# A change to a kernel

A Trainium2 kernel in raw Bass. Each change is traced through the code before it is run; then its result is given, and at the end why.

## The inputs

From the reference program:

~~~python
kernel_name = 'mk_xattn_ffn_d1_seqx_r8_15c625'
~~~

The reference program's inputs, by name, type and shape:

~~~text
x: float32 [64, 128, 128]
ctx_1024: float32 [64, 120, 128]
mask_BxS2_bf0: bool [64, 120]
L0_xattn_wq: float32 [128, 128]
L0_xattn_bq: float32 [128]
L0_xattn_wk: float32 [128, 128]
L0_xattn_bk: float32 [128]
L0_xattn_wv: float32 [128, 128]
L0_xattn_bv: float32 [128]
L0_xattn_wo: float32 [128, 128]
L0_xattn_bo: float32 [128]
L0_ffn_gate_w: float32 [128, 8]
L0_ffn_bias: float32 [8]
L0_ffn_up_w: float32 [8, 128, 512]
L0_ffn_up_b: float32 [8, 512]
L0_ffn_down_w: float32 [8, 512, 128]
L0_ffn_down_b: float32 [8, 128]
L0_ffn_sw_up: float32 [128, 512]
L0_ffn_sb_up: float32 [512]
L0_ffn_sw_down: float32 [512, 128]
L0_ffn_sb_down: float32 [128]
~~~

## The kernel

This version passes the check below. Parts that the changes do not touch are left out, as marked.

~~~python
from contextlib import ExitStack
import numpy as np
import concourse.bass as bass
from concourse import mybir
F32 = mybir.dt.float32
F32R = mybir.dt.float32r
BF16 = mybir.dt.bfloat16
U8 = mybir.dt.uint8
I32 = mybir.dt.int32
ALU = mybir.AluOpType
ACT = mybir.ActivationFunctionType
AX = mybir.AxisListType
NB, LQ, LK, D = 64, 128, 120, 128
NE, FF = 8, 512
GB = 4
NG = NB // GB
T = GB * LQ
TK = GB * LK
BIG = float(2.0 ** 100)
EPS = 1e-5
# ... lines 21 to 38 stand in the diff
    c[:, C_ONES:C_ONES + 128] = (m // 8 == j).astype(np.float32).reshape(-1)
    kk, qq = np.arange(128)[:, None], np.arange(128)[None, :]
    c[:, C_TRIL:C_TRIL + 128] = (kk <= qq)
    return c
class Queues:
    def __init__(self, sem):
        self.sem, self.sems, self.count = sem, {}, {}
        self.ops = {n: [] for n in ("tensor", "vector", "scalar", "gpsimd", "sync")}
    def add(self, engine, fn, wait=(), sig=None, by=1):
        token = None
        if sig is not None:
            if sig not in self.sems:
                self.sems[sig], self.count[sig] = self.sem(sig), 0
            self.count[sig] += by
            token = (sig, self.count[sig])
        self.ops[engine].append((fn, [w for w in wait if w is not None], sig, by))
        return token
    def play(self, engine, eng):
        seen = {}
        for fn, wait, sig, by in self.ops[engine]:
            for name, value in wait:
                if seen.get(name, 0) < value:
                    eng.wait_ge(self.sems[name], value)
                    seen[name] = value
            ins = fn(eng)
            if sig is not None:
                ins.then_inc(self.sems[sig], by)
# ... lines 66 to 71 stand in the diff
        Q = Queues(lambda n: ctx.enter_context(nc.semaphore(n)))
        def pe(fn, wait=(), sig=None):
            return Q.add("tensor", fn, wait, sig)
        def dve(fn, wait=(), sig=None):
            return Q.add("vector", fn, wait, sig)
        def act(fn, wait=(), sig=None):
            return Q.add("scalar", fn, wait, sig)
        def pool(fn, wait=(), sig=None):
            return Q.add("gpsimd", fn, wait, sig)
# ... lines 81 to 87 stand in the diff
        trilb = sb("trilb", [128, 128], BF16)
        onesb = sb("onesb", [128, 128], BF16)
        vis = sb("vis", [128, 64], BF16)
        visi = sb("visi", [128, 16], I32)
        visu = visi[:, :].bitcast(U8)
        poison = sb("poison", [128, 64])
        pz = sb("pz", [128, 64])
        pt_ = sb("pt_", [128, 2])
        nhalf = sb("nhalf", [128, 4])
        uph = sb("uph", [128, EXPERTS, FF], F32R)
        upl = sb("upl", [128, EXPERTS, FF], F32R)
        dnh = sb("dnh", [128, EXPERTS, 4, 128], F32R)
# ... lines 100 to 113 stand in the diff
        gwh = sb("gwh", [128, 8], F32R)
        gwl = sb("gwl", [128, 8], F32R)
        gb = sb("gb", [8, 1])
        ngb = sb("ngb", [8, 1])
        xs_ = [sb(f"x{i}", [128, GB, 128]) for i in range(2)]
        x1_ = [sb(f"x1_{i}", [128, GB, 128]) for i in range(2)]
        xhat = sb("xhat", [128, GB, 128])
        xth = sb("xth", [128, T], F32R)
        xtl = sb("xtl", [128, T], F32R)
# ... lines 123 to 130 stand in the diff
        rstd = sb("rstd", [128, GB])
        st2 = sb("st2", [128, GB, 6])
        mv2 = sb("mv2", [128, GB, 2])
        ve2 = sb("ve2", [128, GB])
        rstd2 = sb("rstd2", [128, GB])
# ... lines 136 to 142 stand in the diff
        qblk_ = [sb(f"qblk{i}", [128, 4, 4, 128], F32R) for i in range(2)]
        NP = 5
        prob = [sb(f"prob{i}", [128, 512]) for i in range(NP)]
        vm_ = [sb(f"vm{i}", [128, 16, 32]) for i in range(2)]
        nm = sb("nm", [128, 16])
# ... lines 148 to 152 left out
        er = sb("er", [8, T])
        s1 = sb("s1", [128, 4, 8])
        s2 = sb("s2", [128, 4, 8])
        eq = sb("eq", [128, 4, 8])
        oh1 = sb("oh1", [128, 4, 8])
        oh2 = sb("oh2", [128, 4, 8])
        m1 = sb("m1", [128, 4])
        m2 = sb("m2", [128, 4])
# ... lines 161 to 171 stand in the diff
        ar = sb("ar", [128, 4])
        def f(ap):
            return ap.bitcast(F32)
        spare = [(i, None) for i in range(len(ATT))]
        def bank():
            i, last_read = spare.pop(0)
            return i, ATT[i], last_read
        def give(i, last_read):
            spare.append((i, last_read))
        t_con = dma(con[:, :], consts, sig="d_con")
        for dst, src in ((wv[:, :], wvT), (wo[:, :], woT), (gwf[:, :], gate_w), (gb[:, :], gbias),
# ... lines 183 to 195 stand in the diff
            prev = t_free_x.get(n - 2)
            dma(xs_[p][:, :, :], x[GB * n:GB * n + GB].rearrange("b q d -> q b d"), wait=[prev], sig=f"d_x{p}")
# ... lines 198 to 204 stand in the diff
        t_vis = dma(visi[0:LK, :], maskT, sig="d_vis")
        t_ub = dma(upb[:, 0, :], sb_upT, sig="d_fb")
        t_ub = dma(upb[:, 1:, :], up_bT.rearrange("p (e c) -> p e c", e=8), sig="d_fb")
        t_ub = dma(dnb[:, 0:1], sb_downT, sig="d_fb")
        t_ub = dma(dnb[:, 1:], down_bT, sig="d_fb")
        t_nh = pool(lambda e: e.memset(nhalf[:, :], -0.5), sig="p_nh")
        t_z = pool(lambda e: e.memset(f(kblk[:, :, :, :]), 0.0), sig="p_zk")
# ... lines 212 to 234 stand in the diff
        pe(lambda e, bk=bk: e.matmul(bk[:, 0:64], trilb[0:LK, :], vis[0:LK, :], start=True, stop=True),
           wait=[t, t_id, t_one])
        t = pe(lambda e, bk=bk: e.matmul(bk[:, 64:128], onesb[0:LK, :], vis[0:LK, :], start=True, stop=True,
                                         skip_group_check=True), sig="m_vis")
        dve(lambda e, bk=bk: e.tensor_reduce(pt_[:, 0:1], bk[:, 64:128], AX.X, ALU.add), wait=[t], sig="v_poi")
        t = dve(lambda e, bk=bk: e.tensor_scalar(pz[:, :], bk[:, 0:64], 0.0, 3e38, ALU.is_equal, ALU.mult), sig="v_poi")
        give(i, t)
        t = dve(lambda e: e.tensor_scalar(pt_[:, 1:2], pt_[:, 0:1], 0.0, None, ALU.is_gt), wait=[t], sig="v_poi")
        t = dve(lambda e: e.tensor_scalar(poison[:, :], pz[:, :], pt_[:, 1:2], 10.0, ALU.mult, ALU.mult),
                wait=[t], sig="v_poi")
        t_poison = dve(lambda e: e.tensor_tensor(pz[:, :], poison[:, :], poison[:, :], ALU.subtract),
                       wait=[t], sig="v_poi")
        stage_free = [None] * NP
        t_fw = {}
        k = 0
        for ex in range(EXPERTS):
            for what in range(2):
                s = prob[k % NP]
                if what == 0:
                    src = sw_up if ex == 0 else up_w[ex - 1]
                    dst = s[:, :]
                    h, l = uph[:, ex, :], upl[:, ex, :]
                else:
                    src = (sw_down if ex == 0 else down_w[ex - 1]).rearrange("(c p) h -> p c h", p=128)
                    dst = s[:, :].rearrange("p (c h) -> p c h", c=4)
                    h = dnh[:, ex, :, :].rearrange("p c h -> p (c h)")
                    l = dnl[:, ex, :, :].rearrange("p c h -> p (c h)")
                td = dma(dst, src, wait=[stage_free[k % NP]], sig=f"d_w{k % NP}")
                ta = act(lambda e, h=h, s=s: e.activation(h, s[:, :], ACT.Copy), wait=[td], sig="a_wh")
                tp = pool(lambda e, h=h, l=l, s=s: e.tensor_tensor(l, s[:, :], f(h), ALU.subtract),
                          wait=[ta, td], sig="p_wl")
                stage_free[k % NP] = tp
                t_fw[ex] = tp
# ... lines 268 to 274 stand in the diff
            for b in range(GB):
                t = dve(lambda e, b=b: e.bn_aggr(agg[:, b, :], stats[:, b, :]), wait=[t], sig=f"v_ag{tag}")
            return dve(lambda e: e.tensor_scalar(v[:, :], agg[:, :, 1], EPS, None, ALU.add),
                       wait=[t], sig=f"v_ve{tag}")
        def a_ln(n):
            xt = xs_[n % 2]
# ... lines 281 to 297 stand in the diff
                t = dve(lambda e, b=b: e.tensor_scalar(
                    xhat[:, b, :], xt[:, b, :], mv[:, b, 0:1], rstd[:, b:b + 1], ALU.subtract, ALU.mult),
                    wait=[S["rs", n], S.get(("xt2", n - 1))], sig="v_xh")
            S["xhat", n] = t
            S["xb", n] = pool(lambda e: e.tensor_tensor(
                xt[:, :, :], xt[:, :, :], bob[:, :].unsqueeze(1).to_broadcast([128, GB, 128]), ALU.add),
                wait=[t, t_small], sig="p_xb")
        def tr4(src, wait, sig):
            i, bk, free = bank()
            for b in range(GB):
                t = pe(lambda e, b=b: e.transpose(bk[:, 128 * b:128 * b + 128], src[:, b, :], ident),
                       wait=[*wait, free], sig=sig)
            return i, bk, t
        def split(n, i, bk, t, hi, lo, wait, tag):
            th = act(lambda e: e.activation(hi[:, :], bk[:, :], ACT.Copy), wait=[t, *wait], sig=f"a_{tag}")
            tl = dve(lambda e: e.tensor_tensor(lo[:, :], bk[:, :], f(hi[:, :]), ALU.subtract),
                     wait=[th, *wait], sig=f"v_{tag}")
            give(i, tl)
            return tl
        def a_xT(n):
            S["xT", n] = i, bk, t = tr4(xhat, [S["xhat", n], t_con], "m_xT")
# ... lines 319 to 361 stand in the diff
            tm = dve(lambda e: e.tensor_reduce(nm[:, 4 * g:4 * g + 4], bk[:, 0:480].rearrange("p (j k) -> p j k", j=4),
                                               AX.X, ALU.max, negate=True),
                     wait=[t, S.get("nm_free")], sig="v_mx")
            give(i, tm)
# ... lines 366 to 372 stand in the diff
            S["nm", n, b] = dve(lambda e: e.tensor_tensor(nm2[:, :, 1], nm[:, :], f(nmh[:, :]), ALU.subtract),
                                wait=[t, S.get("nmT_read")], sig="v_nm")
            S["nm_free"] = S["nm", n, b]
        def a_nmT(n, b):
            i, bk, free = bank()
            for g in range(4):
                t = pe(lambda e, g=g: e.transpose(bk[0:8, 128 * g:128 * g + 128],
                                                  nm2[:, 4 * g:4 * g + 4, :].rearrange("p a b -> p (a b)"), ident),
                       wait=[S["nm", n, b], free], sig="m_nT")
            S["nmT_read"] = t
            S["nmT", n, b] = i, bk, t
        def a_nmTe(n, b):
            i, bk, t = S["nmT", n, b]
            te = dve(lambda e: e.tensor_copy(nmt[:, :, :], bk[0:8, :].rearrange("p (g q) -> p g q", g=4)),
                     wait=[t, S.get("nmt_free")], sig="v_nT")
            give(i, te)
            q = (GB * n + b) % 2
            for j in range(4):
                t = dma(f(qblk_[q][32 * j + 24:32 * j + 26, :, j, :]), f(nmt[2 * j:2 * j + 2, :, :]),
# ... lines 392 to 417 stand in the diff
            s = (4 * (GB * n + b) + g) % NP
            pe(lambda e: e.matmul(bk[0:LK, :], kst[:, g, LK * b:LK * b + LK],
                                  qblk_[q][:, g, :, :].rearrange("p a b -> p (a b)"), start=True, stop=False),
               wait=[S["qb", n, b], free])
            t = pe(lambda e: e.matmul(bk[0:LK, :].rearrange("p (j k) -> p j k", j=4), maskb[:, b, :],
                                      identb[:, :].unsqueeze(1).to_broadcast([128, 4, 128]), start=False, stop=True),
# ... lines 424 to 431 stand in the diff
            S["P", n, b, g] = te
        ones32 = con[:, C_ONES:C_ONES + 128].rearrange("p (j m) -> p j m", j=4)
        def a_PV(n, b):
            i, bk, free = bank()
            vm = vm_[(GB * n + b) % 2]
            for half in range(2):
                for j in range(4):
                    for g in range(4):
                        s = (4 * (GB * n + b) + g) % NP
                        w = vm[:, 4 * g + j, :] if half == 0 else ones32[:, j, :]
                        t = pe(lambda e, g=g, j=j, s=s, w=w, half=half: e.matmul(
                            bk[32 * g:32 * g + 32, 128 * half:128 * half + 128], w,
                            prob[s][:, 128 * j:128 * j + 128], start=(j == 0), stop=(j == 3), skip_group_check=True),
                            wait=[S["P", n, b, g], S["vm", n, b], free, t_zp],
# ... lines 446 to 448 left out
            S["PVd", GB * n + b] = t
            S["PV", n, b] = i, bk, t
        def a_norm(n, b):
            i, bk, t = S["PV", n, b]
            tr = dve(lambda e: e.reciprocal(rsum[:, :], bk[:, 128:256]), wait=[t, S.get("oT")], sig="v_rs")
            to = dve(lambda e: e.tensor_tensor(oT[:, :], bk[:, 0:128], rsum[:, :], ALU.mult),
                     wait=[tr, S.get("Wo")], sig="v_oT")
            give(i, to)
            S["oT"] = to
        def a_wo(n, b):
            i, bk, free = bank()
            t = pe(lambda e: e.matmul(bk[:, 0:128], oT[:, :], wo[:, :], start=True, stop=True),
                   wait=[S["oT"], t_small, free], sig="m_wo")
            S["Wo"] = t
            S["wo", n, b] = i, bk, t
        def a_x1(n, b):
            i, bk, t = S["wo", n, b]
            xt, x1 = xs_[n % 2], x1_[n % 2]
            t = dve(lambda e: e.scalar_tensor_tensor(
                out=x1[:, b, :], in0=bk[:, 0:128], scalar=pz[:, GB * n + b:GB * n + b + 1], in1=xt[:, b, :],
                op0=ALU.add, op1=ALU.add), wait=[t, S["xb", n], t_poison, S.get(("outd", n - 2))], sig="v_x1")
            give(i, t)
# ... lines 471 to 473 left out
        def a_ln2(n):
            t = ln_a(n, x1_[n % 2], st2, mv2, ve2, [S["x1", n]], "2")
            S["rs2", n] = pool(lambda e: e.tensor_tensor(rstd2[:, :], ve2[:, :], nhalf[:, :], ALU.pow),
                               wait=[t, S.get(("xh2", n - 1))], sig="p_rs2")
        def a_xn2(n):
            x1 = x1_[n % 2]
            for b in range(GB):
                t = dve(lambda e, b=b: e.tensor_scalar(
                    xhat[:, b, :], x1[:, b, :], mv2[:, b, 0:1], rstd2[:, b:b + 1], ALU.subtract, ALU.mult),
                    wait=[S["rs2", n], S["xt1", n]], sig="v_xh2")
            S["xh2", n] = t
        def a_x2T(n):
            S["x2T", n] = i, bk, t = tr4(xhat, [S["xh2", n]], "m_x2T")
            S["xt2", n] = t
        def a_x2Ts(n):
            i, bk, t = S["x2T", n]
            S["ft", n] = split(n, i, bk, t, fth_[n % 2], ftl_[n % 2],
                               [S.get(("upd", n - 2)), S.get(("rt", n - 2))], "ft")
        def a_router(n):
            i, bk, free = bank()
            h, l = fth_[n % 2], ftl_[n % 2]
            pe(lambda e: e.matmul(bk[0:8, :], gwh[:, :], h[:, :], start=True, stop=False),
               wait=[S["ft", n], t_gw, free])
# ... lines 497 to 499 left out
            S["er", n] = act(lambda e: e.activation(er[:, :], bk[0:8, :], ACT.Exp, scale=-1.0, bias=ngb[:, 0:1]),
                             wait=[t, t_gw, S.get(("erT", n - 1))], sig="a_er")
            give(i, S["er", n])
        def a_erT(n):
            i, bk, free = bank()
            for b in range(GB):
                t = pe(lambda e, b=b: e.transpose(bk[:, 8 * b:8 * b + 8], er[:, 128 * b:128 * b + 128], ident[0:8, 0:8]),
                       wait=[S["er", n], free], sig="m_eT")
            S["erT", n] = t
            t = dve(lambda e: e.tensor_scalar(s2[:, :, :], bk[:, 0:32].rearrange("p (b e) -> p b e", b=4), 1.0, None,
                                              ALU.add), wait=[t], sig="v_top")
            give(i, t)
            S["top"] = dve(lambda e: e.reciprocal(s1[:, :, :], s2[:, :, :]), wait=[t], sig="v_top")
        prio = con[:, C_PRIO:C_PRIO + 32].rearrange("p (b e) -> p b e", b=4)
        def bc(a):
            return a[:, :].unsqueeze(2).to_broadcast([128, 4, 8])
        def first(src, m, oh):
            def step(fn):
                S["top"] = dve(fn, wait=[S["top"]], sig="v_top")
            step(lambda e: e.tensor_reduce(m[:, :], src[:, :, :], AX.X, ALU.max))
            step(lambda e: e.tensor_tensor(eq[:, :, :], src[:, :, :], bc(m), ALU.is_equal))
            step(lambda e: e.tensor_tensor(eq[:, :, :], eq[:, :, :], prio, ALU.mult))
            step(lambda e: e.tensor_reduce(pm[:, :], eq[:, :, :], AX.X, ALU.max))
            step(lambda e: e.tensor_tensor(oh[:, :, :], eq[:, :, :], bc(pm), ALU.is_equal))
        def a_top1(n):
            first(s1, m1, oh1)
            S["top"] = dve(lambda e: e.scalar_tensor_tensor(
                out=s2[:, :, :], in0=oh1[:, :, :], scalar=-4.0, in1=s1[:, :, :], op0=ALU.mult, op1=ALU.add),
                wait=[S["top"]], sig="v_top")
        def a_top2(n):
# ... lines 530 to 532 left out
            step(lambda e: e.tensor_tensor(oh1[:, :, :], oh1[:, :, :], oh2[:, :, :], ALU.add))
            step(lambda e: e.tensor_tensor(s1[:, :, :], s1[:, :, :], oh1[:, :, :], ALU.mult))
            step(lambda e: e.scalar_tensor_tensor(out=m1[:, :], in0=m1[:, :], scalar=1e-6, in1=m2[:, :],
                                                  op0=ALU.add, op1=ALU.add))
            step(lambda e: e.reciprocal(m2[:, :], m1[:, :]))
            step(lambda e: e.scalar_tensor_tensor(out=wgt[:, :, :], in0=s1[:, :, :], scalar=0.1, in1=bc(m2),
                                                  op0=ALU.mult, op1=ALU.mult), wait=[S.get("wT")])
        def a_wT(n):
            i, bk, free = bank()
            S["wT"] = t = pe(lambda e: e.transpose(bk[0:32, 0:128], wgt[:, :, :].rearrange("p b e -> p (b e)"), ident),
                             wait=[S["top"], free], sig="m_wT")
            t = dve(lambda e: e.tensor_copy(wts[:, :], bk[0:32, 0:128]), wait=[t, S.get(("wd", n - 1))], sig="v_wT")
            give(i, t)
            S["wd", n] = dma(w_dram[n % 2], wts[:, :], wait=[t, S.get(("wbl", n - 2))], sig=f"d_wd{n % 2}")
        def f_wb(n, ex):
            m = (8 * n + ex - 1) % NW
            S["wb", n, ex] = dma(
                wb_[m][:, :].rearrange("p (b q) -> p b q", b=4),
                w_dram[n % 2].rearrange("(b e) q -> e b q", b=4)[ex - 1].partition_broadcast(128),
                wait=[S["wd", n], S.get(("wbf", m))], sig=f"d_wb{m}")
            S["wbl", n] = S["wb", n, ex]
# ... lines 554 to 564 stand in the diff
                S["upd", n] = S["up", k]
# ... lines 566 to 591 stand in the diff
            if cc < 3:
                return
            q = EXPERTS * n + ex
            if ex == 0:
                S["eo", q] = dve(lambda e: e.tensor_scalar(acc[:, :], bk[:, :], dnb[:, 0:1], 0.1, ALU.add, ALU.mult),
                                 wait=[t, t_ub, S.get(("accT", n - 1))], sig="v_eo")
                S["acc"] = S["eo", q]
                return
            w = (8 * n + ex - 1) % NW
            S["eo", q] = dve(lambda e: e.scalar_tensor_tensor(
                out=eo_[q % 2][:, :], in0=bk[:, :], scalar=dnb[:, ex:ex + 1], in1=wb_[w][:, :],
                op0=ALU.add, op1=ALU.mult), wait=[t, S["wb", n, ex], S.get(("ea", q - 2))], sig="v_eo")
            S["wbf", w] = S["eo", q]
            S["ea", q] = pool(lambda e: e.tensor_tensor(acc[:, :], acc[:, :], eo_[q % 2][:, :], ALU.add),
                              wait=[S["eo", q], S["acc"]], sig="p_ac")
            S["acc"] = S["ea", q]
        def f_fin(n):
            i, bk, free = bank()
            for b in range(GB):
                t = pe(lambda e, b=b: e.transpose(bk[:, 128 * b:128 * b + 128], acc[:, 128 * b:128 * b + 128], ident),
                       wait=[S["acc"], free], sig="m_fT")
# ... lines 613 to 616 left out
            t = dve(lambda e: e.tensor_scalar(am[:, :], am[:, :], 1e-6, None, ALU.add), wait=[t], sig="v_fin")
            t = dve(lambda e: e.reciprocal(ar[:, :], am[:, :]), wait=[t], sig="v_fin")
            for b in range(GB):
                tt = dve(lambda e, b=b: e.scalar_tensor_tensor(
                    out=x1[:, b, :], in0=bk[:, 128 * b:128 * b + 128], scalar=ar[:, b:b + 1], in1=x1[:, b, :],
                    op0=ALU.mult, op1=ALU.add), wait=[t], sig="v_fin")
            give(i, tt)
            S["outd", n] = dma(out[GB * n:GB * n + GB].rearrange("b q d -> q b d"), x1[:, :, :], wait=[tt],
                               sig=f"d_out{n % 2}")
        plan = {}
        def at(slot, fn, *args):
# ... lines 628 to 686 stand in the diff
            Q.play("sync", e)
# ... lines 688 to 693 stand in the diff
        @block.vector
        def _(e):
            Q.play("vector", e)
        @block.gpsimd
        def _(e):
            Q.play("gpsimd", e)
        @block.tensor
        def _(e):
            Q.play("tensor", e)
def kernel(**inputs):
    import concourse.bacc as bacc
    from concourse.bass_utils import run_bass_kernel_spmd
    def a(name):
        return np.asarray(inputs[name])
    def c(v):
        return np.ascontiguousarray(v)
    mask = c(a("mask_BxS2_bf0")).view(np.uint8)
    arrays = {
        "x": c(a("x")),
        "ctxT": c(a("ctx_1024").transpose(2, 0, 1).reshape(D, NB * LK)),
        "mask": mask.view(np.int32),
        "maskT": c(mask.T).view(np.int32),
        "wqT": c(a("L0_xattn_wq").T),
# ... lines 717 to 724 stand in the diff
        "gbias": c(a("L0_ffn_bias").reshape(8, 1)),
        "up_w": c(a("L0_ffn_up_w")),
        "up_bT": c(a("L0_ffn_up_b").reshape(8, 4, 128).transpose(2, 0, 1).reshape(128, 32)),
        "down_w": c(a("L0_ffn_down_w")),
        "down_bT": c(a("L0_ffn_down_b").T),
        "sw_up": c(a("L0_ffn_sw_up")),
        "sb_upT": c(a("L0_ffn_sb_up").reshape(4, 128).T),
        "sw_down": c(a("L0_ffn_sw_down")),
        "sb_downT": c(a("L0_ffn_sb_down").reshape(128, 1)),
# ... lines 734 to 737 left out
    for name, v in arrays.items():
        feeds[f"in_{name}"] = v
        args.append(nc.dram_tensor(f"in_{name}", v.shape, mybir.dt.from_np(v.dtype), kind="ExternalInput").ap())
    args.append(nc.dram_tensor("out_0", (NB, LQ, D), F32, kind="ExternalOutput").ap())
# ... lines 742 to 744 left out
~~~

## The check

Each version is built for the chip and then run in the instruction-level simulator with its race detector on. The run must end, and the outputs must be finite and agree with the reference within bounds. A version can fail by a data race, a semaphore race, a deadlock, NaN or inf, wrong values, a read of memory that it has not written, or a refusal by the build. The simulator fills memory that was never written with NaN and refuses most reads of bytes that still belong to an earlier tile.

## Change 1, to the kernel above

~~~diff
--- before.py
+++ after.py
@@ -21,18 +21,18 @@
 SCALE = float(1.0 / np.sqrt(8.0))
 EXPERTS = NE + 1
 CH = EXPERTS * 4
-START = 38
-C_ID, C_CAUS, C_NMQ, C_NMK, C_KONE, C_PRIO, C_ONES, C_TRIL, C_N = 0, 128, 248, 249, 250, 251, 283, 411, 539
+C_ID, C_CAUS, C_PRIO, C_ONES, C_TRIL, C_N = 0, 128, 248, 280, 408, 536
+RG = 4
+LAG = 3
+GAP = 6
+P0 = 12
+START = P0 + 3 * GAP + 18
+HI_ON_DVE = ()
 def constants():
     c = np.zeros((128, C_N), np.float32)
     c[:, C_ID:C_ID + 128] = np.eye(128)
     q, k = np.arange(128)[:, None], np.arange(LK)[None, :]
     c[:, C_CAUS:C_CAUS + LK] = np.where(k > q, -BIG, 0.0)
-    row = np.arange(128)
-    part, dd = row % 32 // 8, row % 8
-    c[:, C_NMQ] = np.where(part == 2, -1.0, 0.0)
-    c[:, C_NMK] = np.where(part == 1, -1.0, 0.0)
-    c[:, C_KONE] = np.where((part == 3) & (dd < 2), 1.0, 0.0)
     c[:, C_PRIO:C_PRIO + 32] = np.tile(8.0 - np.arange(8), 4)
     j = np.arange(4)[:, None]
     m = np.arange(32)[None, :]
@@ -66,6 +66,8 @@
 def xattn_moe_kernel(nc, x, ctxT, mask, maskT, wqT, wkT, wvT, woT, bqT, bkT, bv, bo, gate_w, gbias,
                      up_w, up_bT, down_w, down_bT, sw_up, sb_upT, sw_down, sb_downT, consts, out):
     w_dram = nc.dram_tensor("w_scratch", (2, 32, 128), F32, kind="Internal").ap()
+    q_dram = nc.dram_tensor("q_scratch", (2, 4, 32, T), F32, kind="Internal").ap()
+    k_dram = nc.dram_tensor("k_scratch", (2, 4, 32, TK), F32, kind="Internal").ap()
     with ExitStack() as ctx:
         def sb(name, shape, dt=F32):
             return ctx.enter_context(nc.sbuf_tensor(name, shape, dt))
@@ -81,7 +83,7 @@
         def dma(dst, src, wait=(), sig=None, queue="sync"):
             return Q.add(queue, lambda e: e.dma_start(dst, src), wait, sig, 16)
         banks = [ctx.enter_context(nc.psum_tensor(f"bank{i}", [128, 512], F32)) for i in range(8)]
-        UPB, DNB, ATT = banks[0:2], banks[2:4], banks[4:8]
+        UPB, DNB, ATT = banks[0:3], banks[3:4], banks[4:8]
         con = sb("con", [128, C_N])
         ident = con[:, C_ID:C_ID + 128]
         identb = sb("identb", [128, 128], BF16)
@@ -100,14 +102,13 @@
         dnl = sb("dnl", [128, EXPERTS, 4, 128], F32R)
         upb = sb("upb", [128, EXPERTS, 4])
         dnb = sb("dnb", [128, EXPERTS])
-        wqh = sb("wqh", [128, 16, 4, 8], F32R)
-        wql = sb("wql", [128, 16, 4, 8], F32R)
-        wkh = sb("wkh", [128, 16, 4, 8], F32R)
-        wkl = sb("wkl", [128, 16, 4, 8], F32R)
+        wqh = sb("wqh", [128, 128], F32R)
+        wql = sb("wql", [128, 128], F32R)
+        wkh = sb("wkh", [128, 128], F32R)
+        wkl = sb("wkl", [128, 128], F32R)
         wv = sb("wv", [128, 128])
         wo = sb("wo", [128, 128])
-        bqr = sb("bqr", [128, 4])
-        bkr = sb("bkr", [128, 4])
+        bqk = sb("bqk", [128, 2])
         bvb = sb("bvb", [128, 128])
         bob = sb("bob", [128, 128])
         gwf = sb("gwf", [128, 8])
@@ -123,8 +124,7 @@
         fth_ = [sb(f"fth{i}", [128, T], F32R) for i in range(2)]
         ftl_ = [sb(f"ftl{i}", [128, T], F32R) for i in range(2)]
         cxf = sb("cxf", [128, TK])
-        cxh = sb("cxh", [128, TK], F32R)
-        cxl = sb("cxl", [128, TK], F32R)
+        cxh, cxl = xth[:, 0:TK], xtl[:, 0:TK]
         st = sb("st", [128, GB, 6])
         mv = sb("mv", [128, GB, 2])
         ve = sb("ve", [128, GB])
@@ -136,7 +136,9 @@
         keyb = [sb(f"keyb{i}", [128, GB, LK // 4], I32) for i in range(2)]
         maskb = sb("maskb", [128, GB, LK], BF16)
         px = sb("px", [128, T])
-        pr = sb("pr", [128, T], F32R)
+        ph = sb("ph", [128, T], F32R)
+        pl = sb("pl", [128, T], F32R)
+        vv = sb("vv", [128, GB, 128])
         qst = sb("qst", [128, 4, T], F32R)
         kst = sb("kst", [128, 4, TK], F32R)
         kblk = sb("kblk", [128, 4, 4, LK], F32R)
@@ -161,11 +163,11 @@
         pm = sb("pm", [128, 4])
         wgt = sb("wgt", [128, 4, 8])
         wts = sb("wts", [32, 128])
-        NW = 3
+        NW = 2
         wb_ = [sb(f"wb{i}", [128, T]) for i in range(NW)]
         gf_ = [sb(f"gf{i}", [128, T]) for i in range(2)]
-        gh_ = [sb(f"gh{i}", [128, T], F32R) for i in range(3)]
-        gl_ = [sb(f"gl{i}", [128, T], F32R) for i in range(3)]
+        gh_ = [sb(f"gh{i}", [128, T], F32R) for i in range(RG)]
+        gl_ = [sb(f"gl{i}", [128, T], F32R) for i in range(RG)]
         eo_ = [sb(f"eo{i}", [128, T]) for i in range(2)]
         acc = sb("acc", [128, T])
         am = sb("am", [128, 4])
@@ -183,13 +185,8 @@
                          (bvb[:, :], bv.partition_broadcast(128)), (bob[:, :], bo.partition_broadcast(128)),
                          (xhat[:, 0, :], wqT), (xhat[:, 1, :], wkT)):
             t_small = dma(dst, src, sig="d_small")
-        t_bz = pool(lambda e: e.memset(bqr[:, :], 0.0), sig="p_bz")
-        t_bz = pool(lambda e: e.memset(bkr[:, :], 0.0), sig="p_bz")
-        for j in range(4):
-            for part in range(3):
-                r = 32 * j + 8 * part
-                t_bias = dma(bqr[r:r + 8, :], bqT[8 * j:8 * j + 8, :], wait=[t_bz], sig="d_bias")
-                t_bias = dma(bkr[r:r + 8, :], bkT[8 * j:8 * j + 8, :], wait=[t_bz], sig="d_bias")
+        t_bias = dma(bqk[:, 0:1], bqT, sig="d_bias")
+        t_bias = dma(bqk[:, 1:2], bkT, sig="d_bias")
         t_load = {}
         def load(n):
             p = n % 2
@@ -198,7 +195,8 @@
             t_load[n] = dma(keyb[p][:, :, :], mask[GB * n:GB * n + GB, :].partition_broadcast(128),
                             wait=[t_mask.get(n - 2)], sig=f"d_x{p}")
         def load_ctx(n):
-            t_ctx[n] = dma(cxf[:, :], ctxT[:, TK * n:TK * n + TK], wait=[t_cxl.get(n - 1)], sig="d_ctx")
+            t_ctx[n] = dma(cxf[:, :], ctxT[:, TK * n:TK * n + TK], wait=[t_cxl.get(n - 1), S.get(("cx", n - 1))], sig="d_ctx")
+        S = {}
         t_free_x, t_mask, t_ctx, t_cxl = {}, {}, {}, {}
         load(0)
         load_ctx(0)
@@ -212,23 +210,25 @@
         t_zq = None
         for qb in qblk_:
             t_zq = pool(lambda e, qb=qb: e.memset(f(qb[:, :, :, :]), 0.0), sig="p_zq")
-        for w in (wqh, wql, wkh, wkl):
-            t_zw = pool(lambda e, w=w: e.memset(f(w[:, :, :, :]), 0.0), sig="p_zw")
+        t_zs = pool(lambda e: e.memset(f(qst[:, :, :]), 0.0), sig="p_zs")
+        t_zs2 = pool(lambda e: e.memset(f(kst[:, :, :]), 0.0), sig="p_zs")
+        t_o = pool(lambda e: e.memset(f(ph[0:2, 0:TK]), 1.0), sig="p_zs")
+        for j in range(4):
+            t_tail = dma(f(kst[32 * j + 24:32 * j + 26, :, :]),
+                         f(ph[0:2, 0:TK]).unsqueeze(1).to_broadcast([2, 4, TK]), wait=[t_zs2, t_o], sig="d_tail")
+        S["pd"] = t_tail
         for v in vm_:
             t_zv = pool(lambda e, v=v: e.memset(v[:, :, :], 0.0), sig="p_zv")
         t_one = pool(lambda e: e.memset(onesb[:, :], 1.0), sig="p_one")
         for src, wh, wl in ((0, wqh, wql), (1, wkh, wkl)):
-            raw = xhat[:, src, :].rearrange("p (h o d) -> p h o d", h=16, o=1).to_broadcast([128, 16, 3, 8])
-            t = dve(lambda e, wh=wh, raw=raw: e.tensor_copy(wh[:, :, 0:3, :], raw), wait=[t_small, t_zw], sig="v_wh")
-            t_w = dve(lambda e, wh=wh, wl=wl, raw=raw: e.tensor_tensor(
-                wl[:, :, 0:3, :], raw, f(wh[:, :, 0:3, :]), ALU.subtract), wait=[t], sig="v_wl")
+            t = dve(lambda e, wh=wh, src=src: e.tensor_copy(wh[:, :], xhat[:, src, :]), wait=[t_small], sig="v_wh")
+            t_w = dve(lambda e, wh=wh, wl=wl, src=src: e.tensor_tensor(wl[:, :], xhat[:, src, :], f(wh[:, :]),
+                                                                       ALU.subtract), wait=[t], sig="v_wl")
         t = dve(lambda e: e.tensor_copy(gwh[:, :], gwf[:, :]), sig="v_gw")
         dve(lambda e: e.tensor_tensor(gwl[:, :], gwf[:, :], f(gwh[:, :]), ALU.subtract), wait=[t], sig="v_gw")
         t_gw = dve(lambda e: e.tensor_scalar(ngb[:, :], gb[:, :], -1.0, None, ALU.mult), sig="v_gw")
         dve(lambda e: e.tensor_copy(identb[:, :], ident), wait=[t_con], sig="v_id")
         t_id = dve(lambda e: e.tensor_copy(trilb[:, :], con[:, C_TRIL:C_TRIL + 128]), sig="v_id")
-        t_bk = dve(lambda e: e.tensor_scalar(bkr[:, :], bkr[:, :], con[:, C_KONE:C_KONE + 1], None, ALU.add),
-                   wait=[t_bias], sig="v_bk")
         t = dve(lambda e: e.tensor_scalar(vis[0:LK, :], visu[0:LK, :], -1.0, 1.0, ALU.mult, ALU.add),
                 wait=[t_vis], sig="v_vis")
         i, bk, free = bank()
@@ -268,7 +268,6 @@
                 k += 1
         for i in range(NP):
             t_zp = pool(lambda e, i=i: e.memset(prob[i][:, :], 0.0), wait=[stage_free[i]], sig="p_zp")
-        S = {}
         def ln_a(n, src, stats, agg, v, wait, tag):
             for b in range(GB):
                 t = dve(lambda e, b=b: e.bn_stats(stats[:, b, :], src[:, b, :]), wait=wait, sig=f"v_st{tag}")
@@ -281,17 +280,16 @@
             t = ln_a(n, xt, st, mv, ve, [t_load[n], t_w], "1")
             S["rs", n] = pool(lambda e: e.tensor_tensor(rstd[:, :], ve[:, :], nhalf[:, :], ALU.pow),
                               wait=[t, t_nh, S.get(("xhat", n - 1))], sig="p_rs1")
+        def a_msk(n):
             S["msk", n] = dve(lambda e: e.scalar_tensor_tensor(
                 out=maskb[:, :, :], in0=keyb[n % 2][:, :, :].bitcast(U8), scalar=-BIG,
                 in1=con[:, C_CAUS:C_CAUS + LK].unsqueeze(1).to_broadcast([128, GB, LK]),
-                op0=ALU.mult, op1=ALU.min), wait=[t_con, S.get(("Bd", n - 1, 3))], sig="v_msk")
+                op0=ALU.mult, op1=ALU.min), wait=[t_con, t_load[n], S.get(("Bd", n - 1, 3))], sig="v_msk")
             t_mask[n] = S["msk", n]
         def a_ctx(n):
-            t = dve(lambda e: e.tensor_copy(cxh[:, :], cxf[:, :]), wait=[t_ctx[n], S.get(("V", n - 1, 3))], sig="v_ch")
-            S["ch", n] = t
-            S["cx", n] = dve(lambda e: e.tensor_tensor(cxl[:, :], cxf[:, :], f(cxh[:, :]), ALU.subtract),
-                             wait=[t], sig="v_cl")
-            t_cxl[n] = S["cx", n]
+            t = act(lambda e: e.activation(cxh, cxf[:, :], ACT.Copy), wait=[t_ctx[n], S.get(("Qp", n - 1))],
+                    sig="a_ch")
+            S["cx", n] = dve(lambda e: e.tensor_tensor(cxl, cxf[:, :], f(cxh), ALU.subtract), wait=[t], sig="v_cl")
         def a_xhat(n):
             xt = xs_[n % 2]
             for b in range(GB):
@@ -319,43 +317,58 @@
             S["xt1", n] = t
         def a_xTs(n):
             i, bk, t = S["xT", n]
-            S["xt", n] = split(n, i, bk, t, xth, xtl, [S.get(("Qp", n - 1))], "xt")
-        def project(n, g, wh, wl, ch, cl, N, wait, bias, nmc, dst, tag):
-            i, bk, free = bank()
-            cols = lambda w: w[:, 4 * g:4 * g + 4, :, :].rearrange("p a b c -> p (a b c)")
-            pe(lambda e: e.matmul(bk[:, 0:N], cols(wh), ch[:, :], start=True, stop=False), wait=[*wait, t_w, free])
-            pe(lambda e: e.matmul(bk[:, 0:N], cols(wh), cl[:, :], start=False, stop=False))
-            t = pe(lambda e: e.matmul(bk[:, 0:N], cols(wl), ch[:, :], start=False, stop=True), sig=f"m_{tag}")
-            ta = act(lambda e: e.activation(px[:, 0:N], bk[:, 0:N], ACT.Identity, bias=bias[:, g:g + 1]),
-                     wait=[t, t_bk, t_bias, S.get("px")], sig=f"a_{tag}")
+            S["xt", n] = split(n, i, bk, t, xth, xtl, [S["Kp", n]], "xt")
+        def project(n, wh, wl, ch, cl, N, wait, col, dram, dst, free_dst, tag):
+            i, bk, free = bank()
+            pe(lambda e: e.matmul(bk[:, 0:N], wh[:, :], ch, start=True, stop=False), wait=[*wait, t_w, free])
+            pe(lambda e: e.matmul(bk[:, 0:N], wh[:, :], cl, start=False, stop=False))
+            S[tag + "p", n] = t = pe(lambda e: e.matmul(bk[:, 0:N], wl[:, :], ch, start=False, stop=True),
+                                     sig=f"m_{tag}")
+            ta = act(lambda e: e.activation(px[:, 0:N], bk[:, 0:N], ACT.Identity, bias=bqk[:, col:col + 1]),
+                     wait=[t, t_bias, S.get("px")], sig=f"a_{tag}")
             give(i, ta)
-            tr = dve(lambda e: e.tensor_copy(pr[:, 0:N], px[:, 0:N]), wait=[ta, S.get("px")], sig=f"v_{tag}r")
-            S["px"] = dve(lambda e: e.scalar_tensor_tensor(
-                out=dst[:, g, :], in0=f(pr[:, 0:N]), scalar=con[:, nmc:nmc + 1], in1=px[:, 0:N],
-                op0=ALU.mult, op1=ALU.add), wait=[tr, t_con, S.get((tag + "free", n - 1))], sig=f"v_{tag}y")
-            return t, S["px"]
-        def a_k(n, g):
-            _, S["Ks", n] = project(n, g, wkh, wkl, cxh, cxl, TK, [S["cx", n]], bkr, C_NMK, kst, "K")
-        def a_q(n, g):
-            S["Qp", n], S["Qs", n] = project(n, g, wqh, wql, xth, xtl, T, [S["xt", n]], bqr, C_NMQ, qst, "Q")
+            th = dve(lambda e: e.tensor_copy(ph[:, 0:N], px[:, 0:N]), wait=[ta, S.get("pd")], sig=f"v_{tag}h")
+            S["px"] = tl = dve(lambda e: e.tensor_tensor(pl[:, 0:N], px[:, 0:N], f(ph[:, 0:N]), ALU.subtract),
+                               wait=[th, S.get("pd")], sig=f"v_{tag}l")
+            dma(dram[0].rearrange("g r t -> (g r) t"), f(ph[:, 0:N]), wait=[th, S.get(("stk" + tag, n - 1))], sig=f"d_{tag}w")
+            td = dma(dram[1].rearrange("g r t -> (g r) t"), f(pl[:, 0:N]), wait=[tl], sig=f"d_{tag}w")
+            S["pd"] = td
+            S["w" + tag, n] = td
+        def stack(n, dram, parts, dst, free_dst, tag):
+            for j in range(4):
+                for part, hl in enumerate(parts):
+                    r = 32 * j + 8 * part
+                    t = dma(f(dst[r:r + 8, :, :]), dram[hl, :, 8 * j:8 * j + 8, :].rearrange("g d t -> d g t"),
+                            wait=[S["w" + tag, n], free_dst, t_tail], sig=f"d_{tag}s")
+            S["stk" + tag, n] = t
+        def a_k(n):
+            project(n, wkh, wkl, cxh, cxl, TK, [S["cx", n]], 1, k_dram, kst, None, "K")
+        def a_ks(n):
+            stack(n, k_dram, (0, 1, 0), kst, S.get(("Bd", n - 1, 3)), "K")
+        def a_q(n):
+            project(n, wqh, wql, xth[:, :], xtl[:, :], T, [S["xt", n]], 0, q_dram, qst, None, "Q")
+        def a_qs(n):
+            stack(n, q_dram, (0, 0, 1), qst, S.get(("qst_free", n - 1)), "Q")
         def a_kblk(n, b):
             t = None
             for j in range(4):
                 t = dma(f(kblk[32 * j:32 * j + 32, :, j, :]), f(kst[32 * j:32 * j + 32, :, LK * b:LK * b + LK]),
-                        wait=[S["Ks", n], S.get(("Ad", prev(n, b))), t_z], sig="d_kb")
+                        wait=[S["stkK", n], S.get(("Ad", prev(n, b))), t_z, t_tail], sig="d_kb")
             S["kb", n, b] = t
+            S["kbl", n] = t
         def prev(n, b, back=1):
             return GB * n + b - back
         def a_qblk(n, b):
             q = (GB * n + b) % 2
             for j in range(4):
                 t = dma(f(qblk_[q][32 * j:32 * j + 24, :, j, :]), f(qst[32 * j:32 * j + 24, :, 128 * b:128 * b + 128]),
-                        wait=[S["Qs", n], S.get(("Bdone", prev(n, b, 2))), t_zq], sig=f"d_qb{q}")
+                        wait=[S["stkQ", n], S.get(("Bdone", prev(n, b, 2))), t_zq], sig=f"d_qb{q}")
+            S["qcopied"] = t
         def a_A(n, b, g):
             i, bk, free = bank()
             pe(lambda e: e.matmul(bk[:, 0:480], qst[:, g, 128 * b:128 * b + 128],
                                   kblk[:, g, :, :].rearrange("p a b -> p (a b)"), start=True, stop=False),
-               wait=[S["kb", n, b], S["Qs", n], free])
+               wait=[S["kb", n, b], S["stkQ", n], t_zs, free])
             t = pe(lambda e: e.matmul(bk[:, 0:480].rearrange("p (j k) -> p j k", j=4), identb[:, :],
                                       maskb[:, b, :].unsqueeze(1).to_broadcast([128, 4, LK]), start=False, stop=True),
                    wait=[S["msk", n], t_id], sig="m_A")
@@ -366,7 +379,7 @@
             S["mx", n, b] = tm
             S["Ad", GB * n + b] = t
             if b == 3:
-                S["Qfree", n] = t
+                S["Aend", n] = t
         def a_nm(n, b):
             t = dve(lambda e: e.tensor_copy(nmh[:, :], nm[:, :]), wait=[S["mx", n, b]], sig="v_nm")
             dve(lambda e: e.tensor_copy(nm2[:, :, 0], f(nmh[:, :])), wait=[t, S.get("nmT_read")], sig="v_nm")
@@ -392,26 +405,28 @@
                         wait=[te, S.get(("Bdone", prev(n, b, 2))), t_zq], sig=f"d_qb{q}")
             S["qb", n, b] = t
             S["nmt_free"] = t
-        def a_V(n, b):
-            i, bk, free = bank()
-            p = (GB * n + b) % 2
-            cs = cxf_T(n, b)
-            pe(lambda e: e.matmul(bk[0:LK, 0:128], cs[0], wv[:, :], start=True, stop=False),
-               wait=[S["cx", n], t_small, free])
-            t = pe(lambda e: e.matmul(bk[0:LK, 0:128], cs[1], wv[:, :], start=False, stop=True), sig="m_V")
-            S["V", n, b] = t
-            vm = vm_[p]
-            free_v = S.get(("PVd", prev(n, b, 2)))
+        def a_V(n):
+            i, bk, free = bank()
+            for b in range(GB):
+                t = pe(lambda e, b=b: e.matmul(bk[0:LK, 128 * b:128 * b + 128], cxf[:, LK * b:LK * b + LK], wv[:, :],
+                                               start=True, stop=True, skip_group_check=True),
+                       wait=[t_ctx[n], t_small, free], sig="m_V")
+            S["Vp", n] = t
+            t_cxl[n] = t
+            te = dve(lambda e: e.tensor_tensor(
+                vv[0:LK, :, :], bk[0:LK, :].rearrange("p (b d) -> p b d", b=4),
+                bvb[0:LK, :].unsqueeze(1).to_broadcast([LK, GB, 128]), ALU.add),
+                wait=[t, t_small, S.get(("vm", n - 1, 3))], sig="v_V")
+            give(i, te)
+            S["V", n] = te
+        def a_vm(n, b):
+            vm = vm_[(GB * n + b) % 2]
             for j in range(4):
-                te = dve(lambda e, j=j: e.tensor_tensor(
+                t = pool(lambda e, j=j: e.tensor_copy(
                     vm[0:LK, :, :].rearrange("p (g j) m -> p g j m", g=4)[:, :, j, 8 * j:8 * j + 8],
-                    bk[0:LK, 0:128].rearrange("p (g j d) -> p g j d", g=4, j=4)[:, :, j, :],
-                    bvb[0:LK, :].rearrange("p (g j d) -> p g j d", g=4, j=4)[:, :, j, :], ALU.add),
-                    wait=[t, t_small, t_zv, free_v], sig="v_V")
-            give(i, te)
-            S["vm", n, b] = te
-        def cxf_T(n, b):
-            return f(cxh[:, LK * b:LK * b + LK]), f(cxl[:, LK * b:LK * b + LK])
+                    vv[0:LK, b, :].rearrange("p (g j d) -> p g j d", g=4, j=4)[:, :, j, :]),
+                    wait=[S["V", n], t_zv, S.get(("PVd", prev(n, b, 2)))], sig="p_vm")
+            S["vm", n, b] = t
         def a_B(n, b, g):
             i, bk, free = bank()
             q = (GB * n + b) % 2
@@ -424,8 +439,6 @@
                    sig="m_B")
             S["Bdone", GB * n + b] = t
             S["Bd", n, b] = t
-            if b == 3:
-                S["Kfree", n] = t
             te = act(lambda e: e.activation(prob[s][0:LK, :], bk[0:LK, :], ACT.Exp, scale=SCALE),
                      wait=[t, S.get(("pfree", s)), t_zp], sig="a_ex")
             give(i, te)
@@ -554,11 +567,11 @@
         def f_up(n, c):
             ex, cc = c // 4, c % 4
             k = CH * n + c
-            bk = UPB[k % 2]
+            bk = UPB[k % 3]
             h, l = fth_[n % 2], ftl_[n % 2]
             cols = slice(128 * cc, 128 * cc + 128)
             pe(lambda e: e.matmul(bk[:, :], uph[:, ex, cols], h[:, :], start=True, stop=False),
-               wait=[S["ft", n], t_fw[ex], S.get(("gelu", k - 2))])
+               wait=[S["ft", n], t_fw[ex], S.get(("gelu", k - 3))])
             pe(lambda e: e.matmul(bk[:, :], uph[:, ex, cols], l[:, :], start=False, stop=False))
             S["up", k] = pe(lambda e: e.matmul(bk[:, :], upl[:, ex, cols], h[:, :], start=False, stop=True), sig="m_up")
             if c == CH - 1:
@@ -566,26 +579,29 @@
         def f_gelu(n, c):
             ex, cc = c // 4, c % 4
             k = CH * n + c
-            S["gelu", k] = act(lambda e: e.activation(gf_[k % 2][:, :], UPB[k % 2][:, :], ACT.Gelu,
+            S["gelu", k] = act(lambda e: e.activation(gf_[k % 2][:, :], UPB[k % 3][:, :], ACT.Gelu,
                                                       bias=upb[:, ex, cc:cc + 1]),
                                wait=[S["up", k], t_ub, S.get(("lo", k - 2))], sig="a_ge")
         def f_hi(n, c):
             k = CH * n + c
-            S["hi", k] = act(lambda e: e.activation(gh_[k % 3][:, :], gf_[k % 2][:, :], ACT.Copy),
-                             wait=[S["gelu", k], S.get(("dn", k - 3))], sig="a_gh")
+            wait = [S["gelu", k], S.get(("dn", k - RG))]
+            if k % 6 in HI_ON_DVE:
+                S["hi", k] = dve(lambda e: e.tensor_copy(gh_[k % RG][:, :], gf_[k % 2][:, :]), wait=wait, sig="v_gh")
+            else:
+                S["hi", k] = act(lambda e: e.activation(gh_[k % RG][:, :], gf_[k % 2][:, :], ACT.Copy), wait=wait,
+                                 sig="a_gh")
         def f_lo(n, c):
             k = CH * n + c
-            S["lo", k] = dve(lambda e: e.tensor_tensor(gl_[k % 3][:, :], gf_[k % 2][:, :], f(gh_[k % 3][:, :]),
+            S["lo", k] = dve(lambda e: e.tensor_tensor(gl_[k % RG][:, :], gf_[k % 2][:, :], f(gh_[k % RG][:, :]),
                                                        ALU.subtract),
-                             wait=[S["hi", k], S.get(("dn", k - 3))], sig="v_gl")
+                             wait=[S["hi", k], S.get(("dn", k - RG))], sig="v_gl")
         def f_down(n, c):
             ex, cc = c // 4, c % 4
             k = CH * n + c
-            m = (EXPERTS * n + ex) % 2
-            bk = DNB[m]
-            h, l = gh_[k % 3], gl_[k % 3]
+            bk = DNB[0]
+            h, l = gh_[k % RG], gl_[k % RG]
             pe(lambda e: e.matmul(bk[:, :], dnh[:, ex, cc, :], h[:, :], start=(cc == 0), stop=False),
-               wait=[S["hi", k], S["lo", k], S.get(("eo", EXPERTS * n + ex - 2))])
+               wait=[S["hi", k], S["lo", k], S.get(("eo", EXPERTS * n + ex - 1))])
             pe(lambda e: e.matmul(bk[:, :], dnl[:, ex, cc, :], h[:, :], start=False, stop=False))
             S["dn", k] = t = pe(lambda e: e.matmul(bk[:, :], dnh[:, ex, cc, :], l[:, :], start=False, stop=(cc == 3)),
                                 sig="m_dn")
@@ -628,59 +644,66 @@
             plan.setdefault(slot, []).append((fn, args))
         for n in range(NG):
             o = CH * n
+            at(o + 0, a_ctx, n)
+            at(o + 0, a_V, n)
             at(o + 0, a_ln, n)
-            at(o + 0, a_ctx, n)
+            at(o + 1, a_k, n)
             at(o + 1, a_xhat, n)
+            at(o + 2, a_ks, n)
             at(o + 2, a_xT, n)
             at(o + 3, a_xTs, n)
             if n + 1 < NG:
                 at(o + 3, load_ctx, n + 1)
-            for g in range(4):
-                at(o + 2 + g, a_k, n, g)
-                at(o + 4 + g, a_q, n, g)
-            for b in range(GB):
-                at(o + 8 + 3 * b - (b > 0), a_kblk, n, b)
-                at(o + 8 + 3 * b, a_qblk, n, b) if b < 2 else at(o + 18 + 3 * (b - 2), a_qblk, n, b)
-                at(o + 9 + 3 * b, a_A, n, b, 0)
-                at(o + 9 + 3 * b, a_A, n, b, 1)
-                at(o + 10 + 3 * b, a_A, n, b, 2)
-                at(o + 10 + 3 * b, a_A, n, b, 3)
-                at(o + 11 + 3 * b, a_nm, n, b)
-                at(o + 12 + 3 * b, a_nmT, n, b)
-                at(o + 13 + 3 * b, a_nmTe, n, b)
-                at(o + 13 + 3 * b, a_V, n, b)
+            at(o + 4, a_q, n)
+            at(o + 6, a_qs, n)
+            at(o + 5, a_msk, n)
+            at(o + 6, a_kblk, n, 0)
+            for b in range(GB):
+                p = o + P0 + GAP * b
+                if b:
+                    at(p - 4, a_kblk, n, b)
+                at(p, a_qblk, n, b)
+                at(p, a_A, n, b, 0)
+                at(p, a_A, n, b, 1)
+                at(p + 1, a_A, n, b, 2)
+                at(p + 1, a_A, n, b, 3)
+                at(p + 2, a_nm, n, b)
+                at(p + 3, a_nmT, n, b)
+                at(p + 4, a_nmTe, n, b)
+                at(p + 4, a_vm, n, b)
                 for g in range(4):
-                    at(o + 16 + 3 * b + g // 2, a_B, n, b, g)
-                at(o + 18 + 3 * b, a_PV, n, b)
-                at(o + 19 + 3 * b, a_norm, n, b)
-                at(o + 20 + 3 * b, a_wo, n, b)
-                at(o + 21 + 3 * b, a_x1, n, b)
+                    at(p + 7, a_B, n, b, g)
+                at(p + 9, a_PV, n, b)
+                at(p + 10, a_norm, n, b)
+                at(p + 11, a_wo, n, b)
+                at(p + 12, a_x1, n, b)
+            p = o + P0 + GAP * 3 + 13
             if n + 1 < NG:
-                at(o + 31, load, n + 1)
-            at(o + 31, a_ln2, n)
-            at(o + 32, a_xn2, n)
-            at(o + 33, a_x2T, n)
-            at(o + 34, a_x2Ts, n)
-            at(o + 35, a_router, n)
-            at(o + 36, a_erT, n)
-            at(o + 37, a_top1, n)
-            at(o + 38, a_top2, n)
-            at(o + 39, a_wT, n)
+                at(o + 30, load, n + 1)
+            at(p, a_ln2, n)
+            at(p + 1, a_xn2, n)
+            at(p + 2, a_x2T, n)
+            at(p + 3, a_x2Ts, n)
+            at(p + 4, a_router, n)
+            at(p + 5, a_erT, n)
+            at(p + 6, a_top1, n)
+            at(p + 7, a_top2, n)
+            at(p + 8, a_wT, n)
             for ex in range(1, EXPERTS):
-                at(o + START + 4 * ex - 2, f_wb, n, ex)
-            at(o + START + CH + 4, f_fin, n)
-        for slot in range(START + CH * NG + 5):
+                at(o + START + 4 * ex - 1, f_wb, n, ex)
+            at(o + START + CH + LAG + 2, f_fin, n)
+        for slot in range(START + CH * NG + LAG + 3):
             def ffn(fn, lag):
                 k = slot - START - lag
                 if 0 <= k < CH * NG:
                     fn(k // CH, k % CH)
+            ffn(f_hi, 1)
             ffn(f_up, 0)
-            ffn(f_hi, 1)
             for fn, args in plan.get(slot, []):
                 fn(*args)
             ffn(f_gelu, 0)
             ffn(f_lo, 1)
-            ffn(f_down, 2)
+            ffn(f_down, LAG)
         block = ctx.enter_context(nc.Block())
         @block.sync
         def _(e):
@@ -688,6 +711,8 @@
             for p in range(2):
                 e.wait_ge(Q.sems[f"d_out{p}"], Q.count[f"d_out{p}"])
                 e.wait_ge(Q.sems[f"d_wd{p}"], Q.count[f"d_wd{p}"])
+            for name in ("d_Qw", "d_Kw"):
+                e.wait_ge(Q.sems[name], Q.count[name])
         @block.scalar
         def _(e):
             Q.play("scalar", e)
@@ -717,8 +742,8 @@
         "wkT": c(a("L0_xattn_wk").T),
         "wvT": c(a("L0_xattn_wv").T),
         "woT": c(a("L0_xattn_wo").T),
-        "bqT": c(a("L0_xattn_bq").reshape(4, 4, 8).transpose(1, 2, 0).reshape(32, 4)),
-        "bkT": c(a("L0_xattn_bk").reshape(4, 4, 8).transpose(1, 2, 0).reshape(32, 4)),
+        "bqT": c(a("L0_xattn_bq").reshape(128, 1)),
+        "bkT": c(a("L0_xattn_bk").reshape(128, 1)),
         "bv": c(a("L0_xattn_bv")),
         "bo": c(a("L0_xattn_bo")),
         "gate_w": c(a("L0_ffn_gate_w")),
~~~

### Trace

1. Hunks in order.
- Constants: NMQ, NMK and KONE go; START = 12+18+18 = 48, RG 4, LAG 3, GAP 6, P0 12.
- DRAM scratch `q_dram`, `k_dram`; UPB becomes three banks, DNB one, ATT keeps four.
- Weights shrink to [128,128]; `bqk` replaces `bqr`/`bkr`; `cxh`/`cxl` alias `xth`/`xtl`; `ph`, `pl`, `vv` are new; NW is 2, gh/gl have 4 slots.
- Setup: bias DMAs, `load_ctx` waits, `qst`/`kst` memsets, `d_tail`, weight splits, early `S`.
- `a_msk`, `a_ctx`, `a_xTs`, `project`, `stack`, kblk/qblk/A waits, `a_V`/`a_vm`, FFN rings, plan, final waits and bias layouts.

2. Space in bytes per partition: con -12, four weights -6144, biases -24, cxh/cxl -3840, ph/pl over pr +2048, vv +2048, wb -2048, gh/gl +4096. The net is -3876, so space shrinks.

3. Can the program deadlock? `Q.add` returns tokens only for operations already added, and each engine plays in add order. Every wait points backwards, so no cycle exists. The danger moves to `S.get` of keys that are not set yet.

4. Direct keys, with o = 36n. `Kp` is set at o+1 and read at o+3. `stkK` is set at o+2 and read at o+6. `stkQ` is set at o+6 and read at o+12. `msk` is set at o+5, and `V` at o+0 is read at o+16. All exist. In slot o+51, `a_wT` is appended before `f_wb(n,1)`.

5. Head layout. Channel 32g+8j+d is row 8j+d of scratch group g. `stack` writes rows 32j+8part+d, column block g, as the old columns did. K parts (0,1,0) and Q parts (0,0,1) give hi·hi + lo·hi + hi·lo, matching the old signs. Is any row unwritten? Both tensors are memset whole, and rows 24:26 of kst get ones by `d_tail`. In A the qst tail is zero; in B the ones meet the nm rows. The bias columns, 1 for K and 0 for Q, agree with the two DMAs.

6. Setup order. Tail DMAs wait `t_zs2` and `t_o`, and the stack DMAs wait `t_tail`. `t_o` is p_zs = 3, which covers the qst memset too. `ph` is rewritten only after `S["pd"] = t_tail`. Closed.

7. `ph`/`pl`/`px` between K and Q. `th` waits `pd`, the last d_Kw count, which includes both scratch writes. ACT's next px write waits `tl`. The scratch hi write waits `stkK` of n-1; the lo write follows it on the sync queue, where that wait was already taken. The readers wait the full 32(n+1), so one DMA's partial increments cannot satisfy it.

8. Aliasing of cxh with xth. ACT waits `Qp(n-1)` before writing cxh, and DVE's cxl waits that ACT token. `split` waits `S["Kp", n]`, signalled on K's last matmul. cxf is reloaded after `t_cxl` (V matmuls) and `cx` (DVE, behind the ACT read). Closed.

9. kst overwrite at o+2. B(n-1,3,*) sits at 36(n-1)+37 = o+1, so `Bd` exists. kblk's DMA reads precede A, which precedes B on PE.

10. qst overwrite at o+6 uses `S.get(("qst_free", n - 1))`. Nothing printed sets that key, so it is None. Is the write unordered against A(n-1,3) and qblk(n-1,3)? The stack DMA waits `wQ`, from tl, th, ta, and from the Q projection matmuls at o+4. A is at o-6 and o-5 on PE; the Trainium skill's TensorE page says matmuls complete in program order. The qblk reads increment d_qb{q}, and B(n-1,3) at o+1 waits `qb`, whose count includes them. Both reads are ordered before the write for n = 1 and for n = 15 alike.

11. xhat is shared by LN1 and LN2, and the stages now interleave: a_xhat(n) o+1, a_xT(n) o+2, a_xn2(n-1) o+8, a_x2T(n-1) o+9. `xt2(n-1)` is therefore None at o+1, and xn2(n-1) waits `xt1(n-1)`, not `xt1(n)`. Does xn2 overwrite transposes being read? The split of xT(n) at o+3 put a DVE instruction behind ACT behind those transposes, so DVE at o+8 is past them. x2T(n-2) at o-27 is covered likewise by its split at o-26.

12. maskb: msk at o+5 waits `Bd(n-1,3)`, set at o+1. The moved function regains `t_load[n]`. vv waits `vm(n-1,3)`, set at o-2. vm waits `PVd` two blocks back, at p-3. Pool touches SBUF only. V's four matmuls each complete in disjoint columns, so a bit clear by the next start harms no sum.

13. kblk(b) at p-4 waits `Ad` of the prior block, set at p-5. For b=0, o+6 follows o-5. qblk waits `Bdone` two blocks back, at p-5. Prob slots: B at p+7, PV at p+9, next B at p+13. The pfree assignment lies in left-out lines. The next B comes after PV, as the key needs.

14. FFN: up(k) waits gelu(k-3), gelu(k) waits lo(k-2) added at slot k-1. hi(k), at k+1, waits dn(k-4) from k-1. The single DNB bank waits `eo` of the previous expert, set in the slot before cc=0. The ex=0 eo at START+36n+6 needs accT(n-1), set at +5. The last `acc` update is at +2. f_wb at START+4ex-1 finds wbf of ex-2 from START+4ex-2. The last f_fin, slot START+581, is inside range(START+582).

15. Banks held over slots: nmT at 15, 21, 27, 33; PV at 21, 27, 33, 3; wo at 23, 29, 35, 5; xT at 2; x2T at 9. Two are held at slot 21, and transient users need one more, so four suffice.

16. x1(n-1,3) lands at o+6 and ln2 at o+7; load(n+1) at o+30 follows them. a_x1(n,0) at o+24 finds outd(n-2) from o+17.

17. Weighing: the riskiest access is the qst restack with its never-set key, closed by the `wQ` chain through PE order and the `qb` wait. The xhat reuse closes through the DVE queue. No fault is left on the printed lines, so a pass is the forecast.

Verdict before the run: it passes the check (chance of passing: 82 in 100).

### Result

The version passed the check.

## Why change 1 passed

A near version failed with a data race:

~~~text
RaceCondition: Single-core race (core 0)
READ(maskb) without proper synchronization with prior op WRITE(maskb) which is DVE instruction #89, but this READ is only synchronized with DVE instructions through #76.
Prior Instruction I-6753 : DVE TensorScalarPtr out=[dt.bfloat16@maskb_set:[[480, 128], [1, 480]]] in=[dt.uint8@keyb1_set:[[480, 128], [1, 480]], -1267650600228229400000000000000, dt.float32@con_set+128:[[536, 128], [0, 4], [1, 120]]] op0=AluOpType.mult reverse0=False op1=AluOpType.min reverse1=False apply_transpose=False is_tensor_scalar_addr=False is_scalar_tensor_tensor=True is_tensor_tensor_scan=False negate_second_output=False  update:S[v_msk]++1
[cut]
~~~

From that version to this one:

~~~diff
--- before.py
+++ after.py
@@ -281,8 +281,9 @@
             S["rs", n] = pool(lambda e: e.tensor_tensor(rstd[:, :], ve[:, :], nhalf[:, :], ALU.pow),
                               wait=[t, t_nh, S.get(("xhat", n - 1))], sig="p_rs1")
+        def a_msk(n):
             S["msk", n] = dve(lambda e: e.scalar_tensor_tensor(
                 out=maskb[:, :, :], in0=keyb[n % 2][:, :, :].bitcast(U8), scalar=-BIG,
                 in1=con[:, C_CAUS:C_CAUS + LK].unsqueeze(1).to_broadcast([128, GB, LK]),
-                op0=ALU.mult, op1=ALU.min), wait=[t_con, S.get(("Bd", n - 1, 3))], sig="v_msk")
+                op0=ALU.mult, op1=ALU.min), wait=[t_con, t_load[n], S.get(("Bd", n - 1, 3))], sig="v_msk")
             t_mask[n] = S["msk", n]
         def a_ctx(n):
@@ -656,4 +657,5 @@
             at(o + 4, a_q, n)
             at(o + 6, a_qs, n)
+            at(o + 5, a_msk, n)
             at(o + 6, a_kblk, n, 0)
             for b in range(GB):
~~~

The weakest spot is the single buffer `maskb`, rewritten for each group while the previous group's last block may still need it. With P0 = 12 and GAP = 6, `at(p + 7, a_B, n, b, g)` puts B(n-1,3) at o+1, where o = 36n. `at(o + 5, a_msk, n)` comes after it, so `S.get(("Bd", n - 1, 3))` finds a real token and B's read is finished before the write. The next reader, A(n,0) at o+12, waits `S["msk", n]`.

In the near version the same write sat inside `a_ln`, at o+0. There `Bd` for that block was not yet set, `S.get` gave None and the wait vanished. The write was also queued before a read meant for the old mask, and that read waits on no `v_msk` value for the new group. The message names a DVE write to `maskb` from `keyb1`, so n is odd, and a read synchronised only through DVE instruction #76, not #89. It does not print the reader, but a count of the DVE operations in add order gives it: the mask write of group 1 is #89, and #76 is the `a_nmTe` copy of group 0, block 3, which B(0,3) waits on through `qb`. The original kernel put B's last block at 16+9+1 = 26 of its own 36 slots, ahead of the next `a_ln`, which protected the same lines.

The rule comes from the code: a `get` returns only what was already added.

The trace in hindsight. The forecast was right. Step 12 decided it: it places the mask write at o+5 and `Bd(n-1,3)` at o+1. Step 3 had already named the right danger, `S.get` keys not yet set. Recounted and holding: the space change of -3876 bytes, START + 581 inside the range, B(n-1,3) at o+1, and the qst restack ordered through B's `qb` wait and the Q projection. Step 17 ranks qst as the riskiest access, while the near run shows that `maskb` was an equally tight place. Steps 13 and 14 lean on keys (`pfree`, `accT`) whose setting is not printed; step 10 takes `qst_free` as None and closes the order without it. The pass settles those doubts for the simulator only; on a chip they are not run.

To carry over. When a change re-times software-pipelined stages, compute the slot that sets each `S.get` key and the slot that reads it. If the previous group's last reader is added after the new write, the wait is silently dropped and the reader may see the new data.
